# A change to a kernel

A Trainium2 kernel in raw Bass. Each change is traced through the code before it is run; then its result is given, and at the end why.

## The inputs

The reference program's inputs, by name, type and shape:

~~~text
x: float32 [16, 128, 256]
ctx_1024: float32 [16, 128, 256]
g_xattn: float32 [1]
g_ffn: float32 [1]
L0_xattn_wq: float32 [256, 256]
L0_xattn_bq: float32 [256]
L0_xattn_wk: float32 [256, 256]
L0_xattn_bk: float32 [256]
L0_xattn_wv: float32 [256, 256]
L0_xattn_bv: float32 [256]
L0_xattn_wo: float32 [256, 256]
L0_xattn_bo: float32 [256]
L0_ffn_ln_gamma: float32 [256]
L0_ffn_ln_beta: float32 [256]
L0_ffn_Wr: float32 [8, 256]
L0_ffn_W12: float32 [8, 2048, 256]
L0_ffn_W3: float32 [8, 256, 1024]
~~~

## The kernel

This version passes the check below. Parts that the changes do not touch are left out, as marked.

~~~python
from contextlib import ExitStack
import concourse.bass as bass
from concourse import mybir
F32 = mybir.dt.float32
F32R = mybir.dt.float32r
BF16 = mybir.dt.bfloat16
F16 = mybir.dt.float16
I32 = mybir.dt.int32
U32 = mybir.dt.uint32
ALU = mybir.AluOpType
ACT = mybir.ActivationFunctionType
AX_X = mybir.AxisListType.X
P = 128
SEQS, T, D = 16, 128, 256
H, HD = 16, 16
DC = D // P
SB = 2
XCUT = (0, 2, 6, 11, 16)
NSB = SEQS // SB
# ... lines 20 to 22 left out
E, K, FF = 8, 2, 1024
TOKENS = SEQS * T
CAP = -(-(-(-TOKENS * K * 5 // 4)) // E)
# ... lines 26 to 35 left out
EPS = 1e-5
# ... lines 37 to 41 left out
def gated_block(nc, x, ctxT, gates, biases, wqT, wkT, wvT, woT, bo, gamma, beta, wrT, w12T, w3T, out):
    with ExitStack() as top:
        def sem(name):
            return top.enter_context(nc.semaphore(name))
        def sb(stack, name, shape, dt):
            return stack.enter_context(nc.sbuf_tensor(name, shape, dt))
        buf = nc.dram_tensor("expert_rows", (E * CAP, ROW), F32).ap()
        ident32 = sb(top, "ident32", [P, P], F32)
# ... lines 50 to 53 left out
        pa = ExitStack()
        kM = [sb(pa, f"kM{i}", [P, 2, H, SB * T], F32R) for i in range(2)]
        x_all = sb(pa, "x_all", [P, SEQS * D], F32)
        st_all = sb(pa, "st_all", [P, SEQS, 6], F32)
        mv_all = sb(pa, "mv_all", [P, SEQS, 2], F32)
        rs_all = sb(pa, "rs_all", [P, SEQS], F32)
        ve_all = sb(pa, "ve_all", [P, SEQS], F32)
# ... lines 61 to 93 left out
        before = sb(pa, "before", [P, P], BF16)
# ... lines 95 to 98 left out
        tokid = sb(pa, "tokid", [P, SEQS], I32)
        padrow = sb(pa, "padrow", [P, ROW], F32)
        zrow = sb(pa, "zrow", [P, D], F32)
        mhalf = sb(pa, "mhalf", [P, SEQS], F32)
# ... lines 103 to 105 left out
        mv2 = sb(pa, "mv2", [P, SB, 2], F32)
        lnv = sb(pa, "lnv", [P, SB], F32)
        lnr = sb(pa, "lnr", [P, SB], F32)
        lgc = sb(pa, "lgc", [P, SB, E], F32)
        lgs = sb(pa, "lgs", [P, SB, E], F32)
        lex = sb(pa, "lex", [P, SB, E], F32)
        lsm = sb(pa, "lsm", [P, SB], F32)
        lse = sb(pa, "lse", [P, SB], F32)
        lrc = sb(pa, "lrc", [P, SB], F32)
# ... lines 115 to 121 stand in the diff
        seen_add = sb(pa, "seen_add", [P, E], F32)
        late = sb(pa, "late", [P, SB, E], F32)
# ... lines 124 to 130 stand in the diff
        flagf = sb(pa, "flagf", [P, 1], F32)
        lower = sb(pa, "lower", [P, E, E], F32)
        many_l = sb(pa, "many_l", [P, E, E], F32)
        pastf = sb(pa, "pastf", [P, E], F32)
        slotu = [sb(pa, f"slotu{i}", [P, K * SB], U32) for i in range(2)]
        pa.close()
        pc = top
        wh0 = sb(pc, "wh0", [P, NU, UNIT], F32R)
# ... lines 139 to 143 left out
        hH = [sb(pc, f"hH{c}", [P, FT, w], F32R) for c, (_, w) in enumerate(CHUNKS)]
        hL = [sb(pc, f"hL{c}", [P, FT, w], F32R) for c, (_, w) in enumerate(CHUNKS)]
# ... lines 146 to 149 left out
        bank = [top.enter_context(nc.psum_tensor(f"bank{i}", [P, 512], F32)) for i in range(8)]
        S, Tb, O = bank[0:2], bank[2:4], bank[4:6]
        Xo, Xp = bank[6], bank[7]
        K0, Q0 = bank[4:6]
        Gb, Ub, Yb, Xc = bank[0:2], bank[2:4], bank[4:6], bank[6:8]
        ld_x = [sem(f"ld_x{i}") for i in range(len(XCUT) - 1)]
        ld_ctx = [sem(f"ld_ctx{i}") for i in range(2)]
        ld_wq, ld_wk, ld_wv, ld_wo, ld_wr = (sem(n) for n in ("ld_wq", "ld_wk", "ld_wv", "ld_wo", "ld_wr"))
        ld_b, ld_g, ld_c = sem("ld_b"), sem("ld_g"), sem("ld_c")
        ld_pad, st_x2 = sem("ld_pad"), sem("st_x2")
        ld_st = [sem(f"ld_st{i}") for i in range(2)]
        ld_rows = [sem(f"ld_rows{i}") for i in range(2)]
        ld_rows_rest = sem("ld_rows_rest")
        const_mem, pool_chain = sem("const_mem"), sem("pool_chain")
        pad_ok, ident_ok, const_ok, bias_ok = sem("pad_ok"), sem("ident_ok"), sem("const_ok"), sem("bias_ok")
        gates_ok, pool_ln1, pool_xbo = sem("gates_ok"), sem("pool_ln1"), sem("pool_xbo")
        dve_st, dve_mv1, dve_xn1 = sem("dve_st"), sem("dve_mv1"), sem("dve_xn1")
        pool_xc, pool_xn1 = sem("pool_xc"), sem("pool_xn1")
        pe_xT, act_xT, pe_q, act_q, pe_k, act_kT = (sem(n) for n in ("pe_xT", "act_xT", "pe_q", "act_q", "pe_k", "act_kT"))
        act_q32, act_k32, pool_kl, pool_ql = (sem(n) for n in ("act_q32", "act_k32", "pool_kl", "pool_ql"))
        km_zero, ld_km = [sem("km_zero0"), sem("km_zero1")], [sem("ld_km0"), sem("ld_km1")]
        pe_v, pe_bo, dve_bo, act_vf, act_v1, pool_vr, act_v2, pool_v3 = (sem(n) for n in ("pe_v", "pe_bo", "dve_bo", "act_vf", "act_v1", "pool_vr", "act_v2", "pool_v3"))
# ... lines 172 to 177 stand in the diff
        pool_sent = sem("pool_sent")
        dve_lgs, dve_mem, dve_wp, pe_rk, dve_rk, dve_idx = (sem(n) for n in ("dve_lgs", "dve_mem", "dve_wp", "pe_rk", "dve_rk", "dve_idx"))
        scattered = [sem(f"scattered{i}") for i in range(2)]
        pe_cnt, dve_cnt, flag_ok = sem("pe_cnt"), sem("dve_cnt"), sem("flag_ok")
        act_wh, dve_wl = sem("act_wh"), sem("dve_wl")
        pe_bT, act_bh, dve_bl = sem("pe_bT"), sem("act_bh"), sem("dve_bl")
        pe_gu, act_sil, dve_h, act_hh, dve_hl = (sem(n) for n in ("pe_gu", "act_sil", "dve_h", "act_hh", "dve_hl"))
        dve_passed, pool_passed = sem("dve_passed"), sem("pool_passed")
        pe_out, dve_ysc = sem("pe_out"), sem("dve_ysc")
        added, added2, expert_added = sem("added"), sem("added2"), sem("expert_added")
# ... lines 188 to 193 stand in the diff
            return ((flags >> e) & 1) > 0
        def x_tile(i):
            return x_all[:, bass.ds(i * D, D)]
        block = top.enter_context(nc.Block())
        @block.sync
        def _(sp):
            def load_x(s):
                a, b = XCUT[s], XCUT[s + 1]
# ... lines 202 to 226 left out
            def pad(experts):
                for e in experts:
                    sp.dma_start(buf[e * CAP:(e + 1) * CAP, :].rearrange("(j p) w -> p j w", p=P),
                                 padrow[:, :].unsqueeze(1).to_broadcast([P, CT, ROW])).then_inc(ld_pad, 16)
# ... lines 231 to 263 left out
            def load_weights(e, par, pieces):
                for k in pieces:
                    u = NU * e + k
                    s = (par + k) % 2
                    sp.wait_ge(act_wh, 4 * (u - 1))
                    sp.wait_ge(dve_wl, 4 * (u - 1))
                    if k < DC:
                        sp.dma_start(stage[s][:, :], w12T[e, k * P:(k + 1) * P, :] if isinstance(e, int)
                                     else w12T[bass.ds(e, 1), k * P:(k + 1) * P, :].rearrange("a p f -> p (a f)"))\
                          .then_inc(ld_st[s], 16)
                    else:
                        sp.dma_start(stage[s][:, :].rearrange("p (f d) -> p f d", d=D),
# ... lines 276 to 287 stand in the diff
                if not (isinstance(e, int) and e < 2):
                    sp.wait_ge(expert_added, e - 1)
                load_rows(e, par)
                load_weights(e, par, (2,))
            fetch(1, 1)
            with sp.Fori(1, E // 2) as i:
                fetch(2 * i, 0)
                fetch(2 * i + 1, 1)
        @block.gpsimd
        def _(pool):
# ... lines 298 to 302 left out
            pool.memset(ident32[:, :], 0.0).then_inc(const_mem, 1)
# ... lines 304 to 312 left out
            pool.affine_select(out=ident32[:, :], in_=ident32[:, :], compare_op=ALU.not_equal, fill=1.0, base=0,
# ... lines 314 to 321 left out
            def rstd1(a, b):
                pool.wait_ge(dve_mv1, b)
                then(pool.tensor_scalar(ve_all[:, a:b], mv_all[:, a:b, 1], EPS, None, ALU.add))
                pool.tensor_tensor(rs_all[:, a:b], ve_all[:, a:b], mhalf[:, a:b], ALU.pow).then_inc(pool_ln1, 1)
# ... lines 326 to 333 left out
            pool.tensor_scalar(bq4[:, :], bqkv[:, 0, :], HD ** -0.5, None, ALU.mult).then_inc(bias_ok, 1)
# ... lines 335 to 347 left out
            then(pool.iota(tokid[:, :], pattern=[[P, SEQS]], base=0, channel_multiplier=1))
# ... lines 349 to 359 left out
            def residual(n, par, prev1):
                if prev1:
                    pool.wait_ge(dve_x2, SB * n - SB)
                pool.tensor_tensor(xbo[par][:, :, :], x_all[:, bass.ds(n * SB * D, SB * D)].rearrange("p (i d) -> p i d", d=D),
                                   tbo[:, :].unsqueeze(1).to_broadcast([P, SB, D]), ALU.add).then_inc(pool_xbo, 1)
            def normalize_inputs(n):
                pool.wait_ge(pe_xT, n)
                seqs = bass.ds(n * SB, SB)
                pool.tensor_tensor(xn1[:, :, :], x_all[:, bass.ds(n * SB * D, SB * D)].rearrange("p (i d) -> p i d", d=D),
                                   mv_all[:, seqs, 0].unsqueeze(2).to_broadcast([P, SB, D]), ALU.subtract).then_inc(pool_xc, 1)
                pool.wait_ge(pool_xc, n - 1)
                pool.tensor_tensor(xn1[:, :, :], xn1[:, :, :], rs_all[:, seqs].unsqueeze(2).to_broadcast([P, SB, D]), ALU.mult)\
                    .then_inc(pool_xn1, 1)
            def norm2(m, j):
                i = SB * m + j
                pool.wait_ge(dve_mv2, i + 1).then_inc(pool_passed, 1)
                pool.tensor_scalar(lnv[:, j:j + 1], mv2[:, j, 1:2], 1.0 + EPS, EPS * EPS, ALU.mult, ALU.add).then_inc(pool_rs2, 1)
                pool.wait_ge(pool_rs2, 2 * i + 1)
                pool.tensor_tensor(lnr[:, j:j + 1], lnv[:, j:j + 1], mhalf[:, 0:1], ALU.pow).then_inc(pool_rs2, 1)
            def normalize2(m, mpar, j, reuse):
                i = SB * m + j
                if j == 0 and reuse is not None:
                    pool.wait_ge(scattered[mpar], 16 * K * SB * reuse)
                r = xr[mpar][:, j, 0:D]
                pool.tensor_tensor(r, x_tile(i), mv2[:, j, 0:1].to_broadcast([P, D]), ALU.subtract).then_inc(pool_xg, 1)
                pool.wait_ge(pool_rs2, 2 * i + 2)
                pool.wait_ge(pool_xg, 3 * i + 1)
                pool.tensor_tensor(r, r, lnr[:, j:j + 1].to_broadcast([P, D]), ALU.mult).then_inc(pool_xg, 1)
                pool.wait_ge(pool_xg, 3 * i + 2)
                pool.tensor_tensor(r, r, gab[:, :], ALU.mult).then_inc(pool_xg, 1)
                pool.wait_ge(pool_xg, 3 * i + 3)
                pool.tensor_tensor(r, r, beb[:, :], ALU.add).then_inc(pool_xr, 1)
            def token_numbers(m, mpar):
                if isinstance(m, int) and m == NSB - 1:
                    pool.wait_ge(dve_xr, SB).then_inc(pool_passed, 1)
                pool.tensor_copy(xr[mpar][:, :, D + E:ROW].bitcast(I32), tokid[:, bass.ds(m * SB, SB)].unsqueeze(2)).then_inc(pool_tok, 1)
            def dispatch(m, mpar):
                pool.wait_ge(pool_tok, m + 1).then_inc(pool_passed, 1)
                pool.wait_ge(dve_wp, m + 1).then_inc(pool_passed, 1)
                pool.wait_ge(dve_idx, m + 1).then_inc(pool_passed, 1)
                for r in range(K):
                    for j in range(SB):
                        c = r * SB + j
                        pool.indirect_dma_start(out=buf, out_offset=bass.IndirectOffsetOnAxis(slotu[mpar][:, c:c + 1], 0),
                                                in_=xr[mpar][:, j, :], in_offset=None, bounds_check=E * CAP - 1,
                                                oob_is_err=False).then_inc(scattered[mpar], 16)
            def body(n, par, prev1, prev2, cur, nxt, nxt2, reuse):
                if cur:
                    values_third(n, par)
                    residual(n, par, prev1)
                if nxt:
                    keys_low(n + 1)
                if prev1:
                    norm2(n - 1, 0)
                    if cur:
                        normalize2(n - 1, 1 - par, 0, reuse)
                if nxt2:
                    normalize_inputs(n + 2)
                if nxt:
                    queries_low(n + 1, 1 - par)
                if prev1:
                    norm2(n - 1, 1)
                    if cur:
                        normalize2(n - 1, 1 - par, 1, reuse)
                if nxt:
                    values_rest(n + 1, 1 - par)
                if prev2 and cur:
                    token_numbers(n - 2, par)
                    dispatch(n - 2, par)
# ... lines 429 to 431 left out
            then(pool.tensor_scalar(tbo[:, :], bob[:, :], tg[:, 0:1], None, ALU.mult))
# ... lines 433 to 435 left out
            body(0, 0, False, False, True, True, True, None)
            rstd1(XCUT[2], SEQS)
            body(1, 1, True, False, True, True, True, None)
            pool.wait_ge(ld_pad, 16 * (E + 1))
            body(2, 0, True, True, True, True, True, None)
            body(3, 1, True, True, True, True, True, 1)
            with pool.Fori(2, NSB // 2 - 1) as i:
                body(2 * i, 0, True, True, True, True, True, i - 1)
# ... lines 444 to 450 stand in the diff
            dispatch(NSB - 1, 1)
            pool.memset(lnv[:, :], 1.0).then_inc(pool_sent, 1)
            pool.wait_ge(st_x2, 16 * NSB)
            pool.wait_ge(flag_ok, 2)
            flags = pool.value_load(flag[0:1, 0:1], min_val=0, max_val=2 ** E - 1)
            def add_tile(e, par, c, done):
                pool.wait_ge(dve_ysc, CT * e + c + 1).then_inc(pool_passed, 1)
                pool.indirect_dma_start(out=out, out_offset=bass.IndirectOffsetOnAxis(rows[par][:, c, D + E:ROW].bitcast(U32), 0),
                                        in_=ysc[par][:, c, :], in_offset=None, bounds_check=TOKENS + P - 1,
                                        oob_is_err=True, compute_op=ALU.add).then_inc(done, 16)
# ... lines 461 to 482 left out
        def _(act):
# ... lines 484 to 491 left out
            def input_columns(n):
                act.wait_ge(pe_xT, n + 1)
                act.activation(xT[:, :, :], Xp[:, :].rearrange("p (c t) -> p c t", c=DC), ACT.Copy).then_inc(act_xT, 1)
# ... lines 495 to 534 left out
            def high_probs(G, g, early):
# ... lines 536 to 538 left out
                act.activation(pT[g % 2][:, 0, :, :], Tb[g % 2][:, :].rearrange("p (h t) -> p h t", h=GH), ACT.Copy, scale=PSCALE).then_inc(act_hi, 1)
            def body(n, par, prev1, prev2, cur, nxt):
                for g in range(NG):
                    G = NG * n + g
                    if (cur and g >= 2) or (prev1 and g < 2):
                        high_probs(G - 2, g % 2, not prev1 and g < 4)
                    if g == 0 and prev1:
                        output_columns(SB * (n - 1), Xo)
                    if g == 7 and nxt:
                        values(n + 1, Xp)
                    if g == 2 and prev2:
                        x2_columns(n - 2, Xo)
                    if g == 3 and nxt:
                        keys(n + 1, Xp, True)
                    if cur:
                        exps(G, g, not prev1 and g < 2)
                    if g == 7 and nxt:
                        values1(n + 1, 1 - par)
                    if g == 4 and prev2:
                        exps_of_logits(n - 2)
                    if g == 4 and prev1:
                        output_columns(SB * (n - 1) + 1, Xo)
                    if g == 4 and nxt:
                        queries(n + 1, 1 - par, Xp, True)
                    if g == 0 and nxt:
                        input_columns(n + 1)
                    if g == 1 and prev1 and cur:
                        values2(n, par)
# ... lines 567 to 571 left out
            values(0, Xo)
# ... lines 573 to 575 left out
            act.activation(kM[1][:, 1, :, :].rearrange("p h (a t) -> p (h a) t", t=P),
                           ident32[:, :].unsqueeze(1).to_broadcast([P, 2 * H, P]), ACT.Copy, scale=0.0).then_inc(km_zero[1], 1)
            values2(0, 0)
            body(0, 0, False, False, True, True)
            body(1, 1, True, False, True, True)
            with act.Fori(1, NSB // 2 - 1) as i:
                body(2 * i, 0, True, True, True, True)
                body(2 * i + 1, 1, True, True, True, True)
            body(NSB - 2, 0, True, True, True, True)
            body(NSB - 1, 1, True, True, True, False)
            for g in range(2):
                high_probs(NG * NSB - 2 + g, g, False)
                if g == 0:
                    output_columns(SEQS - 2, Xp)
            x2_columns(NSB - 2, Xo)
            output_columns(SEQS - 1, Xp)
            exps_of_logits(NSB - 2)
            x2_columns(NSB - 1, Xp)
# ... lines 594 to 663 left out
        def _(dve):
# ... lines 665 to 672 left out
            def normalize_inputs(n):
                if not (isinstance(n, int) and n == 0):
                    dve.wait_ge(pe_xT, n)
                for j in range(SB):
                    i = SB * n + j
                    dve.tensor_scalar(xn1[:, j, :], x_tile(i), mv_all[:, bass.ds(i, 1), 0], rs_all[:, bass.ds(i, 1)],
                                      ALU.subtract, ALU.mult).then_inc(dve_xn1, 1)
            def stats2(m, j):
                i = SB * m + j
                dve.wait_ge(dve_x2, i + 1)
# ... lines 683 to 692 stand in the diff
                dve.scalar_tensor_tensor(r, x_tile(i), mv2[:, j, 0:1], gab[:, :], ALU.subtract, ALU.mult).then_inc(dve_xg, 1)
                dve.wait_ge(dve_xg, j + 1)
                dve.scalar_tensor_tensor(r, r, lnr[:, j:j + 1], beb[:, :], ALU.mult, ALU.add).then_inc(dve_xr, 1)
            def clip_logits(m, bank):
                dve.wait_ge(pe_lg, m + 1)
                dve.tensor_scalar(lgc[:, :, :], bank[:, 0:SB * E].rearrange("p (j e) -> p j e", e=E), -CLAMP, CLAMP, ALU.max, ALU.min)\
                   .then_inc(dve_lg, 1)
            def sort_logits(m):
                dve.wait_ge(dve_lg, m + 1).then_inc(dve_passed, 1)
                for j in range(SB):
# ... lines 703 to 709 stand in the diff
                dve.wait_ge(act_ex, m + 1)
                dve.tensor_reduce(lsm[:, :], lex[:, :, :], AX_X, ALU.add).then_inc(dve_r, 1)
            def guard_sum(m):
                dve.wait_ge(dve_r, R_CHAIN * m + 1)
                dve.tensor_scalar(lse[:, :], lsm[:, :], 1e-12, None, ALU.add).then_inc(dve_r, 1)
            def invert_sum(m):
                dve.wait_ge(dve_r, R_CHAIN * m + 2)
                dve.reciprocal(lrc[:, :], lse[:, :]).then_inc(dve_r, 1)
            def expert_probs(m):
# ... lines 719 to 737 stand in the diff
                dve.tensor_scalar(xr[mpar][:, :, D:D + E], prob[:, :, :], tg[:, 1:2], None, ALU.mult).then_inc(dve_wp, 1)
            def shifted_logits(m, bank):
                clip_logits(m, bank)
                sort_logits(m)
                shift_logits(m)
            def all_probs(m, mpar):
                sum_exps(m)
                guard_sum(m)
                invert_sum(m)
                expert_probs(m)
# ... lines 748 to 772 stand in the diff
                   .then_inc(dve_max, 1)
            def low_probs(G, g):
                dve.wait_ge(act_hi, G + 1)
                dve.scalar_tensor_tensor(pT[g % 2][:, 1, :, :], Tb[g % 2][:, :].rearrange("p (h t) -> p h t", h=GH), PSCALE,
                                         pT[g % 2][:, 0, :, :], ALU.mult, ALU.subtract).then_inc(dve_lo, 1)
            def heads_out(kk, k, early):
                ob = O[k % 2][:, 0:8 * VW].rearrange("p (h w) -> p h w", w=VW)
                dve.wait_ge(pe_pv, 2 * kk + 2)
                if not early:
                    dve.wait_ge(dve_on, kk)
                dve.tensor_reduce(osum[:, :, :], ob[:, :, 0:3 * HD].rearrange("p h (c d) -> p h d c", d=HD), AX_X, ALU.add)\
# ... lines 784 to 788 left out
            def heads_scale(kk, k, seq_before):
                if k % 2 == 0 and seq_before is not None:
                    dve.wait_ge(pe_oT, seq_before + 1)
                dve.tensor_tensor(oN[:, (k % 2) * P:(k % 2 + 1) * P].rearrange("p (h d) -> p h d", d=HD), osum[:, :, :],
                                  orec[:, :].unsqueeze(2).to_broadcast([P, 8, HD]), ALU.mult).then_inc(dve_on, 1)
            def gated(n, par, b, bank):
# ... lines 795 to 797 left out
                dve.scalar_tensor_tensor(x_tile(i), bank[:, 0:D], tg[:, 0:1], xbo[par][:, b, :], ALU.mult, ALU.add).then_inc(dve_x2, 1)
            def body(half, par, prev1, prev2, prev3, cur, nxt):
                n = 2 * half + par
                HPS = 2 * SB
                for g in range(NG):
                    G = NG * n + g
                    routed = n - 2 if prev2 else None
                    if g in (2, 6) and prev1:
                        gated(n - 1, 1 - par, g // 4, Xo)
                    if g == 4 and prev2:
                        clip_logits(routed, Xo)
                    elif g == 5 and prev2:
                        sum_exps(routed)
                    elif g == 6 and prev2:
                        sort_experts(routed)
                    if cur:
                        largest(G, g)
                    if g == 4 and prev2:
# ... lines 816 to 823 stand in the diff
                        invert_sum(routed)
                    elif g == 6 and prev2:
                        pick_experts(routed)
                    if g < 2 and cur and not prev1:
                        stats1(*XCUT[2 + g:4 + g])
                    if g in (1, 3) and prev1:
                        k = 2 + g // 2
# ... lines 831 to 836 left out
                    if g == 5 and prev2:
                        expert_probs(routed)
                    if (cur and g >= 2) or (prev1 and g < 2):
                        low_probs(G - 2, g % 2)
                    if g == 6 and prev2:
                        members(routed)
                        gate_columns(routed, par)
                    if g in (2, 6) and prev1:
                        stats2(n - 1, g // 4)
                    if g == 7 and prev2:
                        slots(routed, par, Xo)
            def zero_keys(par, part, half):
                dve.tensor_scalar(kM[par][:, part, half * H // 2:(half + 1) * H // 2, :].rearrange("p h (a t) -> p (h a) t", t=P),
                                  ident32[:, :].unsqueeze(1).to_broadcast([P, H, P]), 0.0, None, ALU.mult).then_inc(km_zero[par], 1)
# ... lines 851 to 865 left out
            dve.tensor_tensor(bob[:, :], bob[:, :], Tb[0][:, 0:D], ALU.add).then_inc(dve_bo, 1)
            dve.wait_ge(const_ok, CONSTS)
            dve.wait_ge(gates_ok, 1)
            body(0, 0, False, False, False, True, True)
            body(0, 1, True, False, False, True, True)
            body(1, 0, True, True, False, True, True)
            body(1, 1, True, True, True, True, True)
            with dve.Fori(2, NSB // 2 - 1) as i:
                body(i, 0, True, True, True, True, True)
                body(i, 1, True, True, True, True, True)
            body(NSB // 2 - 1, 0, True, True, True, True, True)
            body(NSB // 2 - 1, 1, True, True, True, True, False)
            halves = 2 * SEQS
            low_probs(NG * NSB - 2, 0)
            heads_out(halves - 2, 2, False)
            heads_scale(halves - 2, 2, SEQS - 2)
            low_probs(NG * NSB - 1, 1)
            gated(NSB - 1, 1, 0, Xp)
# ... lines 884 to 901 stand in the diff
            dve.tensor_tensor(many_e[:, :], many[:, :], two_e[:, :], ALU.mult).then_inc(dve_cnt, 1)
            dve.wait_ge(dve_cnt, 2)
            dve.tensor_reduce(flagf[:, :], many_e[:, :], AX_X, ALU.add).then_inc(dve_cnt, 1)
            dve.wait_ge(dve_cnt, 3)
            dve.tensor_copy(flag[:, :], flagf[:, :]).then_inc(flag_ok, 1)
            dve.tensor_tensor(many_l[:, :, :], many[:, :].unsqueeze(1).to_broadcast([P, E, E]), lower[:, :, :], ALU.mult).then_inc(dve_cnt, 1)
            dve.wait_ge(dve_cnt, 4)
            dve.tensor_reduce(pastf[:, :], many_l[:, :, :], AX_X, ALU.add).then_inc(dve_cnt, 1)
# ... lines 910 to 939 left out
            def steps(i, par, c, last, first):
                e = 2 * i + par
                w = CHUNKS[c][1]
                for f in range(FT + 1):
                    j = c * FT + f
                    if f < FT:
# ... lines 946 to 949 left out
                        dve.tensor_tensor(hF[j % 2][:, 0:w], sil[j % 2][:, 0:w], Ub[j % 2][:, 0:w], ALU.mult).then_inc(dve_h, 1)
# ... lines 951 to 957 left out
            def weigh(e, par, t, first):
# ... lines 959 to 961 left out
                dve.tensor_scalar(ysc[par][:, t, :], Yb[(par + t) % 2][:, 0:D], rows[par][:, t, bass.ds(D + e, 1)], None, ALU.mult)\
# ... lines 963 to 997 left out
        def _(pe):
            def input_columns(n, first, second):
# ... lines 1000 to 1005 left out
                for c in range(DC):
                    for j in range(SB):
                        ins = nc.tensor.transpose(Xp[:, (c * SB + j) * T:(c * SB + j + 1) * T], xn1[:, j, c * P:(c + 1) * P], ident32[:, :])
                ins.then_inc(pe_xT, 1)
            def queries(n, bank):
                pe.wait_ge(act_xT, n + 1)
                if bank is Xp:
# ... lines 1013 to 1018 left out
            def keys(n, par, bank, use):
                pe.wait_ge(ld_ctx[par], 16 * use)
                if bank is Xp:
# ... lines 1022 to 1033 left out
            def x2_columns(m, mpar, bank):
                if isinstance(m, int) and m == NSB - 1:
                    pe.wait_ge(dve_xr, SB)
                else:
                    pe.wait_ge(pool_xr, SB * m + SB)
                for c in range(DC):
                    for j in range(SB):
                        ins = nc.tensor.transpose(bank[:, (c * SB + j) * T:(c * SB + j + 1) * T], xr[mpar][:, j, c * P:(c + 1) * P], ident32[:, :])
# ... lines 1042 to 1049 left out
            def ranks(m, bank):
                pe.wait_ge(dve_mem, m + 1)
                rk = bank[:, 0:SB * E].rearrange("p (j e) -> p j e", e=E)
                nc.tensor.matmul(rk, before[:, :], member[:, :, :], start=True, stop=False)
                for j in range(1, SB):
                    nc.tensor.matmul(rk[:, j:SB, :], onesb[:, :], member[:, 0:SB - j, :], start=False, stop=False)
                nc.tensor.matmul(rk, onesb[:, :], seen[:, :].unsqueeze(1).to_broadcast([P, SB, E]), start=False, stop=True)\
                    .then_inc(pe_rk, 1)
# ... lines 1058 to 1071 left out
            def prob_columns(G, g, early):
# ... lines 1073 to 1077 left out
                for h in range(GH):
                    ins = nc.tensor.transpose(Tb[g % 2][:, h * T:(h + 1) * T], p32[g % 2][:, h, :], ident32[:, :])
                ins.then_inc(pe_t, 1)
            def weigh_values(G, g, n, par, early):
# ... lines 1082 to 1087 left out
                for h in range(GH):
                    o = ((g % 2) * GH + h) * VW
                    for s in range(2):
                        ins = nc.tensor.matmul(O[k % 2][:, o:o + VW], pT[g % 2][:, s, h, :], V3[par][:, b, GH * hq + h, :],
                                               start=(s == 0), stop=(s == 1))
                ins.then_inc(pe_pv, 1)
            def output_columns(i, bank):
                pe.wait_ge(dve_on, 2 * i + 2)
                for c in range(DC):
                    ins = nc.tensor.transpose(bank[:, c * T:(c + 1) * T], oN[:, c * P:(c + 1) * P], ident32[:, :])
# ... lines 1098 to 1103 left out
            def body(n, par, prev1, prev2, prev3, cur, nxt, use):
                for g in range(NG):
# ... lines 1106 to 1108 left out
                    if g == 7 and prev2:
                        pe.wait_ge(dve_x2, SB * n)
                        ranks(n - 2, Xo)
                    if (cur and g >= 2) or (prev1 and g < 2):
                        prob_columns(G - 2, g % 2, not prev1 and g < 4)
                    if nxt:
                        if g == 2:
                            keys(n + 1, 1 - par, Xp, use)
                        elif g == 4:
                            queries(n + 1, Xp)
                        elif g == 6:
                            pe.wait_ge(act_q32, DC * (n + 2))
                            values(n + 1, 1 - par, Xp)
                    if g == 1 and prev1:
                        project_out(SB * (n - 1), Xo)
                    elif g == 2 and prev2:
                        pe.wait_ge(dve_x2, SB * (n - 1) + 1)
                        x2_columns(n - 2, par, Xo)
                    elif g == 3 and prev2:
                        logits(n - 2, Xo)
                    elif g == 4 and prev1:
                        if prev2:
                            pe.wait_ge(dve_lg, n - 1)
                        else:
                            pe.wait_ge(dve_x2, SB * (n - 1) + 1)
                        output_columns(SB * (n - 1) + 1, Xo)
                    elif g == 5 and prev1:
                        project_out(SB * (n - 1) + 1, Xo)
                    if g == 0 and nxt:
                        input_columns(n + 1, False, not prev1)
                    if cur and g >= 3:
                        weigh_values(G - 3, g - 3, n, par, not prev1 and g < 7)
                    elif prev1 and g < 3:
# ... lines 1142 to 1153 stand in the diff
            input_columns(0, True, False)
            pe.wait_ge(ld_wv, 16)
            values(0, 0, Xo)
            pe.wait_ge(ld_wq, 16)
            queries(0, Q0)
            pe.wait_ge(ld_wo, 16)
            pe.wait_ge(ld_b, 16)
            for c in range(DC):
# ... lines 1162 to 1167 stand in the diff
            body(2, 0, True, True, False, True, True, 2)
            body(3, 1, True, True, True, True, True, 3)
            with pe.Fori(2, NSB // 2 - 1) as i:
                body(2 * i, 0, True, True, True, True, True, i + 1)
                body(2 * i + 1, 1, True, True, True, True, True, i + 2)
            body(NSB - 2, 0, True, True, True, True, True, NSB // 2)
            body(NSB - 1, 1, True, True, True, True, False, None)
            first, second = SEQS - 2, SEQS - 1
            G = NG * NSB
            prob_columns(G - 2, 0, False)
            pe.wait_ge(act_vf, NSB)
            output_columns(first, Xp)
            weigh_values(G - 3, NG - 3, NSB - 1, 1, False)
# ... lines 1181 to 1197 stand in the diff
            pe.wait_ge(dve_idx, NSB)
            nc.tensor.matmul(Xo[:, 0:E], onesb[:, :], seen[:, :], start=True, stop=True).then_inc(pe_cnt, 1)
            def rows_columns(e, par, use, a):
                if a == 0:
                    pe.wait_ge(ld_rows[par], 16 * use)
                c, d = a // 2, a % 2
                o, w = CHUNKS[c]
                if isinstance(e, int) and e == 0 and a < 2:
                    pe.wait_ge(dve_cnt, 1)
                else:
                    pe.wait_ge(dve_bl, 4 * e + a - 1)
                for t in range(w // P):
                    ins = nc.tensor.transpose(Xc[a % 2][:, t * P:(t + 1) * P], rows[par][:, o // P + t, d * P:(d + 1) * P], ident32[:, :])
                ins.then_inc(pe_bT, 1)
            def three(out_ap, parts, start, stop):
                (ah, al), (bh, bl) = parts
# ... lines 1214 to 1221 stand in the diff
                e = 2 * i + par
                o, w = CHUNKS[c]
                for f in range(FT):
                    j = c * FT + f
                    if f == 0:
                        pe.wait_ge(dve_bl, 4 * e + 2 * c + 2)
                    if not first or j >= 2:
                        pe.wait_ge(dve_h, 16 * e + j - 1)
# ... lines 1230 to 1286 left out
def kernel(**inputs):
# ... lines 1288 to 1314 left out
    return r.results[0]["out_tokens"][:TOKENS].reshape(SEQS, T, D)
~~~

## The check

Each version is built for the chip and then run in the instruction-level simulator with its race detector on. The run must end, and the outputs must be finite and agree with the reference within bounds. A version can fail by a data race, a semaphore race, a deadlock, NaN or inf, wrong values, a read of memory that it has not written, or a refusal by the build. The simulator fills memory that was never written with NaN and refuses most reads of bytes that still belong to an earlier tile.

## Change 1, to the kernel above

~~~diff
--- before.py
+++ after.py
@@ -115,7 +115,6 @@
         prob = sb(pa, "prob", [P, SB, E], F32)
         top8 = sb(pa, "top8", [P, SB, 8], F32)
         topi = sb(pa, "topi", [P, SB, 8], U32)
-        ixf = sb(pa, "ixf", [P, K, SB], F32)
         pick = sb(pa, "pick", [P, K, SB, E], F32)
         member = sb(pa, "member", [P, SB, E], BF16)
         seen = sb(pa, "seen", [P, E], BF16)
@@ -124,7 +123,6 @@
         slot0 = sb(pa, "slot0", [P, SB, E], F32)
         slot = sb(pa, "slot", [P, SB, E], F32)
         pslot = sb(pa, "pslot", [P, K, SB, E], F32)
-        slotf = sb(pa, "slotf", [P, K, SB], F32)
         two_e = sb(pa, "two_e", [P, E], F32)
         many = sb(pa, "many", [P, E], F32)
         many_e = sb(pa, "many_e", [P, E], F32)
@@ -172,6 +170,7 @@
         pe_s, dve_max, act_exp = (sem(n) for n in ("pe_s", "dve_max", "act_exp"))
         pe_t, act_hi, dve_lo, pe_pv, dve_os, dve_rec, dve_on = (sem(n) for n in ("pe_t", "act_hi", "dve_lo", "pe_pv", "dve_os", "dve_rec", "dve_on"))
         pe_oT, act_oT, pe_y, dve_x2 = (sem(n) for n in ("pe_oT", "act_oT", "pe_y", "dve_x2"))
+        dve_rs2 = sem("dve_rs2")
         dve_st2, dve_mv2, pool_rs2, pool_xg, pool_xr, dve_xg, dve_xr, pool_tok = (sem(n) for n in (
             "dve_st2", "dve_mv2", "pool_rs2", "pool_xg", "pool_xr", "dve_xg", "dve_xr", "pool_tok"))
         pe_x2T, act_x2T, pe_lg, dve_lg, dve_r, dve_c, act_ex = (sem(n) for n in ("pe_x2T", "act_x2T", "pe_lg", "dve_lg", "dve_r", "dve_c", "act_ex"))
@@ -188,6 +187,8 @@
         xrows = x.rearrange("(i p) d -> p i d", p=P)
         xv = x_all[:, :].rearrange("p (i d) -> p i d", d=D)
         R_CHAIN = 4
+        C_CHAIN = 3
+        R_SLOT = 5
         PIECES = 12
         QW = UNIT // 4
         def more_rows(flags, e):
@@ -276,12 +277,12 @@
                                      w3_piece(e) if isinstance(e, int)
                                      else w3T[bass.ds(e, 1), :, :].rearrange("a (f p) d -> p (a f) d", p=P))\
                           .then_inc(ld_st[s], 16)
-            load_weights(0, 0, (2,))
             for s in range(2):
                 sp.wait_ge(scattered[s], 16 * K * SEQS // 2)
             for (o, w), done in zip(CHUNKS, (ld_rows[0], ld_rows_rest)):
                 if o > 0:
                     sp.wait_ge(ld_rows[0], 16)
+                    load_weights(0, 0, (2,))
                 sp.dma_start(rows[0][:, o // P:(o + w) // P, :], buf[o:o + w, :].rearrange("(c p) w -> p c w", p=P)).then_inc(done, 16)
             def fetch(e, par):
                 load_weights(e, par, (0, 1))
@@ -444,7 +445,6 @@
                 body(2 * i + 1, 1, True, True, True, True, True, i)
             body(NSB - 2, 0, True, True, True, True, False, NSB // 2 - 2)
             body(NSB - 1, 1, True, True, True, False, False, NSB // 2 - 1)
-            body(NSB, 0, True, True, False, False, False, None)
             token_numbers(NSB - 2, 0)
             token_numbers(NSB - 1, 1)
             dispatch(NSB - 2, 0)
@@ -683,10 +683,17 @@
                 dve.bn_stats(st2[:, j, :], x_tile(i)).then_inc(dve_st2, 1)
                 dve.wait_ge(dve_st2, i + 1).then_inc(dve_passed, 1)
                 dve.bn_aggr(mv2[:, j, :], st2[:, j, :]).then_inc(dve_mv2, 1)
+            def rstd2(j):
+                i = SB * (NSB - 1) + j
+                dve.wait_ge(pool_xr, SB * (NSB - 1))
+                dve.wait_ge(dve_mv2, i + 1)
+                dve.tensor_scalar(lnv[:, j:j + 1], mv2[:, j, 1:2], 1.0 + EPS, EPS * EPS, ALU.mult, ALU.add).then_inc(dve_rs2, 1)
+                dve.wait_ge(dve_rs2, 2 * j + 1)
+                dve.tensor_scalar(lnr[:, j:j + 1], lnv[:, j:j + 1], -0.5, None, ALU.pow).then_inc(dve_rs2, 1)
             def normalize2(j):
                 m, mpar = NSB - 1, (NSB - 1) % 2
                 i = SB * m + j
-                dve.wait_ge(pool_rs2, 2 * i + 2)
+                dve.wait_ge(dve_rs2, 2 * j + 2)
                 if j == 0:
                     dve.wait_ge(scattered[mpar], 16 * K * SB * (m // 2))
                 r = xr[mpar][:, j, 0:D]
@@ -703,7 +710,7 @@
                     ins = dve.max(top8[:, j, :], lgc[:, j, :])
                 ins.then_inc(dve_c, 1)
             def shift_logits(m):
-                dve.wait_ge(dve_c, R_CHAIN * m + 1)
+                dve.wait_ge(dve_c, C_CHAIN * m + 1)
                 dve.tensor_tensor(lgs[:, :, :], lgc[:, :, :], top8[:, :, 0:1].to_broadcast([P, SB, E]), ALU.subtract)\
                    .then_inc(dve_lgs, 1)
             def sum_exps(m):
@@ -719,19 +726,16 @@
                 dve.wait_ge(dve_r, R_CHAIN * m + 3)
                 dve.tensor_tensor(prob[:, :, :], lex[:, :, :], lrc[:, :].unsqueeze(2).to_broadcast([P, SB, E]), ALU.mult).then_inc(dve_r, 1)
             def sort_experts(m):
-                dve.wait_ge(dve_c, R_CHAIN * m + 1).then_inc(dve_passed, 1)
+                dve.wait_ge(dve_c, C_CHAIN * m + 1).then_inc(dve_passed, 1)
                 for j in range(SB):
                     ins = dve.max_index(topi[:, j, :], top8[:, j, :], lgc[:, j, :])
                 ins.then_inc(dve_c, 1)
-            def chosen_numbers(m):
-                dve.wait_ge(dve_c, R_CHAIN * m + 2)
-                dve.tensor_copy(ixf[:, :, :], topi[:, :, 0:K].rearrange("p j r -> p r j")).then_inc(dve_c, 1)
             def pick_experts(m):
-                dve.wait_ge(dve_c, R_CHAIN * m + 3)
+                dve.wait_ge(dve_c, C_CHAIN * m + 2)
                 dve.tensor_tensor(pick[:, :, :, :], iota8[:, :].unsqueeze(1).unsqueeze(1).to_broadcast([P, K, SB, E]),
-                                  ixf[:, :, :].unsqueeze(3).to_broadcast([P, K, SB, E]), ALU.is_equal).then_inc(dve_c, 1)
+                                  topi[:, :, 0:K].rearrange("p j r -> p r j").unsqueeze(3).to_broadcast([P, K, SB, E]), ALU.is_equal).then_inc(dve_c, 1)
             def members(m):
-                dve.wait_ge(dve_c, R_CHAIN * m + 4)
+                dve.wait_ge(dve_c, C_CHAIN * m + 3)
                 dve.tensor_tensor(member[:, :, :], pick[:, 0, :, :], pick[:, 1, :, :], ALU.add).then_inc(dve_mem, 1)
             def gate_columns(m, mpar):
                 dve.wait_ge(dve_r, R_CHAIN * m + 4)
@@ -748,25 +752,28 @@
                 gate_columns(m, mpar)
             def choose_experts(m):
                 sort_experts(m)
-                chosen_numbers(m)
                 pick_experts(m)
                 members(m)
-            def slots(m, mpar, bank):
+            def slots(m, mpar, bank, probs_between=False):
                 dve.wait_ge(pe_rk, m + 1)
                 rk = bank[:, 0:SB * E].rearrange("p (j e) -> p j e", e=E)
                 dve.tensor_scalar(late[:, :, :], rk, float(CAP), LATE, ALU.is_ge, ALU.mult).then_inc(dve_rk, 1)
                 dve.tensor_tensor(slot0[:, :, :], rk, ebase[:, :].unsqueeze(1).to_broadcast([P, SB, E]), ALU.add).then_inc(dve_rk, 1)
                 dve.tensor_reduce(seen_add[:, :], member[:, :, :].rearrange("p j e -> p e j"), AX_X, ALU.add).then_inc(dve_rk, 1)
-                dve.wait_ge(dve_rk, 6 * m + 3)
+                if probs_between:
+                    invert_sum(m)
+                dve.wait_ge(dve_rk, R_SLOT * m + 3)
                 dve.tensor_tensor(slot[:, :, :], slot0[:, :, :], late[:, :, :], ALU.add).then_inc(dve_rk, 1)
                 dve.tensor_tensor(seen[:, :], seen[:, :], seen_add[:, :], ALU.add)
-                dve.wait_ge(dve_rk, 6 * m + 4)
+                if probs_between:
+                    expert_probs(m)
+                dve.wait_ge(dve_rk, R_SLOT * m + 4)
                 dve.tensor_tensor(pslot[:, :, :, :], pick[:, :, :, :], slot[:, :, :].unsqueeze(1).to_broadcast([P, K, SB, E]), ALU.mult)\
                    .then_inc(dve_rk, 1)
-                dve.wait_ge(dve_rk, 6 * m + 5)
-                dve.tensor_reduce(slotf[:, :, :], pslot[:, :, :, :], AX_X, ALU.add).then_inc(dve_rk, 1)
-                dve.wait_ge(dve_rk, 6 * m + 6)
-                dve.tensor_copy(slotu[mpar][:, :], slotf[:, :, :].rearrange("p r j -> p (r j)")).then_inc(dve_idx, 1)
+                if probs_between:
+                    gate_columns(m, mpar)
+                dve.wait_ge(dve_rk, R_SLOT * m + 5)
+                dve.tensor_reduce(slotu[mpar][:, :].rearrange("p (r j) -> p r j", j=SB), pslot[:, :, :, :], AX_X, ALU.add).then_inc(dve_idx, 1)
             def largest(G, g):
                 dve.wait_ge(pe_s, G + 1)
                 dve.tensor_reduce(nm[g % 2][:, :], S[g % 2][:, :].rearrange("p (h t) -> p h t", t=T), AX_X, ALU.max, negate=True)\
@@ -816,8 +823,6 @@
                         sort_logits(routed)
                     elif g == 5 and prev2:
                         guard_sum(routed)
-                    elif g == 6 and prev2:
-                        chosen_numbers(routed)
                     if g == 4 and prev2:
                         shift_logits(routed)
                     elif g == 5 and prev2:
@@ -884,18 +889,21 @@
             heads_out(halves - 1, 3, False)
             heads_scale(halves - 1, 3, None)
             stats2(NSB - 1, 0)
+            rstd2(0)
             shifted_logits(NSB - 2, Xo)
             choose_experts(NSB - 2)
             gated(NSB - 1, 1, 1, Xp)
             stats2(NSB - 1, 1)
             normalize2(0)
+            rstd2(1)
+            normalize2(1)
             all_probs(NSB - 2, 0)
-            normalize2(1)
             slots(NSB - 2, 0, Xo)
             shifted_logits(NSB - 1, Xp)
             choose_experts(NSB - 1)
-            all_probs(NSB - 1, 1)
-            slots(NSB - 1, 1, Xp)
+            sum_exps(NSB - 1)
+            guard_sum(NSB - 1)
+            slots(NSB - 1, 1, Xp, True)
             dve.wait_ge(pe_cnt, 1)
             dve.tensor_scalar(many[:, :], Xo[:, 0:E], float(CHUNKS[0][1]), None, ALU.is_gt).then_inc(dve_cnt, 1)
             dve.wait_ge(dve_cnt, 1)
@@ -1142,12 +1150,15 @@
                         weigh_values(G - 3, NG + g - 3, n - 1, 1 - par, False)
                     if g == 0 and prev1:
                         if prev3:
-                            pe.wait_ge(dve_rk, 6 * (n - 3) + 2)
+                            pe.wait_ge(dve_rk, 5 * (n - 3) + 2)
                         elif prev2:
                             pe.wait_ge(dve_x2, SB * (n - 1))
                         else:
                             pe.wait_ge(act_vf, 1)
                         output_columns(SB * (n - 1), Xo)
+            def keep_running(bank, n):
+                for _ in range(n):
+                    nc.tensor.transpose(bank[:, 0:P], ident32[:, :], ident32[:, :])
             pe.wait_ge(ident_ok, 1)
             pe.wait_ge(ld_wk, 16)
             keys(0, 0, K0, 1)
@@ -1162,6 +1173,7 @@
                 ins = nc.tensor.matmul(Tb[0][:, 0:D], bqkv[:, 2, c:c + 1].to_broadcast([P, P]), wo[:, c, :], start=(c == 0), stop=(c == DC - 1))
             ins.then_inc(pe_bo, 1)
             pe.wait_ge(const_ok, CONSTS)
+            keep_running(Tb[1], 28)
             body(0, 0, False, False, False, True, True, 1)
             pe.wait_ge(ld_wr, 16)
             body(1, 1, True, False, False, True, True, 2)
@@ -1181,17 +1193,18 @@
             prob_columns(G - 1, 1, False)
             project_out(first, Xp)
             weigh_values(G - 2, NG - 2, NSB - 1, 1, False)
-            pe.wait_ge(dve_rk, 6 * (NSB - 3) + 2)
+            pe.wait_ge(dve_rk, 5 * (NSB - 3) + 2)
             x2_columns(NSB - 2, 0, Xo)
             weigh_values(G - 1, NG - 1, NSB - 1, 1, False)
             logits(NSB - 2, Xo)
             pe.wait_ge(dve_x2, first + 1)
             output_columns(second, Xp)
             project_out(second, Xp)
+            pe.wait_ge(dve_lg, NSB - 1)
+            ranks(NSB - 2, Xo)
+            keep_running(O[0], 22)
             pe.wait_ge(dve_x2, second + 1)
             x2_columns(NSB - 1, 1, Xp)
-            pe.wait_ge(dve_lg, NSB - 1)
-            ranks(NSB - 2, Xo)
             logits(NSB - 1, Xp)
             pe.wait_ge(dve_lg, NSB)
             ranks(NSB - 1, Xp)
@@ -1214,8 +1227,12 @@
                 nc.tensor.matmul(out_ap, ah, bh, start=start, stop=False)
                 nc.tensor.matmul(out_ap, ah, bl, start=False, stop=False)
                 return nc.tensor.matmul(out_ap, al, bh, start=False, stop=stop)
+            for s in range(2):
+                pe.wait_ge(scattered[s], 16 * K * SEQS // 2)
+            keep_running(O[0], 22)
             for a in range(2):
                 rows_columns(0, 0, 1, a)
+            keep_running(O[0], 10)
             pe.wait_ge(flag_ok, 1)
             flags = pe.value_load(flag[0:1, 0:1], min_val=0, max_val=2 ** E - 1)
             def up(i, par, c, first):
~~~

### Trace

1. Hunks in order:
- SBUF: `ixf` and `slotf` go (16 bytes per partition each), and later `pa` tensors shift slightly.
- Semaphore `dve_rs2`; constants `C_CHAIN = 3`, `R_SLOT = 5`.
- SP: piece 2 of expert 0 moves between the two row loads.
- Pool: `body(NSB, 0, True, True, False, ...)` goes.
- DVE: `rstd2` writes `lnv` and `lnr`; `normalize2` waits on `dve_rs2`.
- DVE: `dve_c` waits are renumbered, `chosen_numbers` goes, and `pick_experts` reads `topi` (U32).
- DVE: `slots` is renumbered, reduces straight into `slotu` (U32), and gets `probs_between`.
- DVE tail: reordered.
- PE: waits become 5*(n-3)+2; `keep_running` writes `Tb[1]` (bank 3) and `O[0]` (bank 4); `ranks(NSB-2, Xo)` moves up; `scattered` waits are added.

2. Removed Pool body, n=8. With `cur` false it ran only `norm2(7,0)` and `norm2(7,1)`: waits on `dve_mv2` 15 and 16, and four `pool_rs2` increments. `dispatch` and `token_numbers` need `prev2 and cur`, so they were not in it. The printed reader of `pool_rs2` 30 and 32 was DVE `normalize2`, now on `dve_rs2`. Pool's own last wait is `2 * i + 2` with i=13, that is 28, reached by `norm2(6,1)`.

3. Does `token_numbers(6,0)` now run too early over `xr[0]`? Pool body 7 passed `scattered[0]` >= 16*4*3 = 192 in `normalize2(6, ...)`, so dispatches 0, 2 and 4 are finished. `token_numbers(7,1)` still waits `dve_xr` 2, and DVE waits `scattered[1]` 192 first. Both are ordered.

4. Does `rstd2` race Pool on `lnv`/`lnr`? `pool.wait`-side readers are `norm2(6,j)` and the `lnr` multiply of `normalize2(6,j)`. DVE waits `pool_xr` >= 14, which follows the multiply through `pool_xg`. To reach 14, Pool needs `dve_mv2` 14, which DVE gives in body 7 at g=6. No cycle. Pool's later `memset(lnv, 1.0)` follows `token_numbers(7)`, whose `dve_xr` 2 follows both `dve_rs2` waits, so the DVE reads are complete.

5. `dve_rs2` by hand: `rstd2(0)` waits 1 and ends at 2; `normalize2(0)` waits 2. `rstd2(1)` waits 3 and ends at 4; `normalize2(1)` waits 4. `lnv` is made after `dve_mv2` 15 or 16. The `pow` has immediate -0.5 on SBUF fp32, with a positive input var*(1+EPS)+EPS². Finite. All same-engine reads have waits, which the Trainium skill's VectorE page requires because the DRAIN does not protect them.

6. `stats2(7,0)` writes `mv2` before `rstd2`'s wait. It stands where it stood, and Pool's stream up to `normalize2(6,1)` is unchanged, so the diff opens nothing there; the lines of `gated` that may order it are left out.

7. `dve_c`: sort_logits, sort_experts and pick_experts give 3 per block. Waits are 3m+1, 3m+2, 3m+3: m=0: 1, 2, 3; m=4: 13, 14, 15; m=7: 22, 23, 24. The increments match.

8. `pick_experts` operand: `topi[:, :, 0:K]` as p r j with E broadcast has steps 1, 8, 0, giving three free dims beside the partition, as many as the pattern form carries. U32 converts on load to fp32; indices 0 to 7 are exact. `max_index` completion is covered by the 3m+2 wait.

9. `dve_rk`: late, slot0, seen_add give 5m+1..3; slot gives 5m+4; pslot 5m+5. The next block starts at 5(m+1)+1. PE's 5*(n-3)+2 marks both reads of `rk` complete: n=3: 2; n=7: 22; tail with NSB-3=5: 27. Exact.

10. Direct reduce to `slotu`: the view "p (r j) -> p r j" keeps column r*SB+j, as `dispatch` indexes it. The sum has one nonzero term, held in fp32 before output conversion; values are integers (LATE's value is not printed, but the former copy converted the same sum). Would a builder precision check refuse a U32 result? It is 4 bytes wide and no printed rule says so; a small risk stays. Old DMA readers of `slotu[1]` are past by `scattered[1]` 192; those of `slotu[0]` by Pool's wait, then `pool_xr`, PE `x2_columns` and `pe_lg`.

11. `probs_between` at m=7: sum and guard give `dve_r` 29 and 30; invert waits 30, expert_probs waits 31, gate_columns waits 32. `dve_wp` becomes 8. Pool's dispatch waits both `dve_wp` 8 and `dve_idx` 8. Closed. `lex` is overwritten by ACT only after `dve_lgs` 8, which follows all_probs(6).

12. PE tail. Moved `ranks(6, Xo)` waits `dve_lg` 7 and `dve_mem` 7. DVE reaches members(6) needing `pe_lg` 7, from `logits(6)` printed earlier on PE, and needing nothing after ranks. `x2_columns(7)` waits `dve_xr` 2, whose DVE path needs `pool_xr` 14 and `scattered[1]` 192 (dispatch 5, `dve_idx` 6). No cycle. `member` is rewritten for m=7 only after slots(6) saw `pe_rk` 7. `ranks(7)` reads `seen` after `dve_mem` 8; slots(7) rewrites it after `pe_rk` 8.

13. `keep_running(O[0], 22)`: does DVE still read bank 4? The last reader is `heads_out(30, 2)`. `output_columns(15)` waited `dve_on` 32, given after that reduce. Half 31 uses `O[1]`. Closed. The later two runs meet no reader before the expert phase; they precede PE's own `Yb` writes in queue order, and the Trainium skill's TensorE page has matmuls complete in program order.

14. `keep_running(Tb[1], 28)` before body 0: printed preparatory work uses `Tb[0]`, `K0`, `Q0`, `Xo`, `Xp`. The first consumer of `Tb[1]` follows `pe_t`. `ident_ok` precedes it, output is fp32, and 128 columns fit a bank. Lines 1162 to 1167 show only `Tb[0]`.

15. PE's added `scattered` waits of 256: four dispatches of 4 DMAs per parity give 16*16 = 256. Dispatch 7 needs `dve_idx` 8, hence `pe_rk` 8, issued before. No cycle with `pe_cnt`.

16. SP move. Capacity is 640, so the second chunk has o > 0 and piece 2 is issued once. It waits `act_wh` and `dve_wl` >= 4, which formerly gated even the first row load, so those arrive without rows. It now waits `scattered` and `ld_rows[0]`, neither needing piece 2: the scatters rest on DVE work before the expert lines. The stage slot is written later than before, which is safe. The split code is in omitted lines.

17. Shift of `pa` tensors: `pc` reuses that space, and sizes are left out, so exact overlap cannot be formed. The shift is a few tens of bytes.

18. Ranking: no certain fault was met. Remaining doubts are the U32 reduce and hidden aliasing. The riskiest new access is DVE writing `lnv`/`lnr` beside Pool, closed by `dve.wait_ge(pool_xr, SB * (NSB - 1))`. The version is expected to pass.

Verdict before the run: it passes the check (chance of passing: 80 in 100).

### Result

The version was refused by the build.

~~~text
ValueError: Not accumulating in float32! This might be a precision bug. Fix or silence `with nc.allow_low_precision(reason=...):`
  line 663, in gated_block: @block.vector
  line 876, in _: body(1, 0, True, True, False, True, True)
  line 852, in body: slots(routed, par, Xo)
  line 776, in slots: dve.tensor_reduce(slotu[mpar][:, :].rearrange("p (r j) -> p r j", j=SB), pslot[:, :, :, :], AX_X, ALU.add).then_inc(dve_idx, 1)
~~~

## Trying a fix

Step 10 named the risk: the builder refuses the `tensor_reduce` of `pslot` because its output `slotu[mpar]` is U32 and not float32. This repair supplies an F32 sum and a separate conversion: `slotf` and the copy return, with six `dve_rk` increments per block, so PE's waits need factor 6 too.

~~~diff
--- before.py
+++ after.py
@@ -124,4 +124,5 @@
         slot = sb(pa, "slot", [P, SB, E], F32)
         pslot = sb(pa, "pslot", [P, K, SB, E], F32)
+        slotf = sb(pa, "slotf", [P, K, SB], F32)
         two_e = sb(pa, "two_e", [P, E], F32)
         many = sb(pa, "many", [P, E], F32)
@@ -189,5 +190,5 @@
         R_CHAIN = 4
         C_CHAIN = 3
-        R_SLOT = 5
+        R_SLOT = 6
         PIECES = 12
         QW = UNIT // 4
@@ -774,5 +775,7 @@
                     gate_columns(m, mpar)
                 dve.wait_ge(dve_rk, R_SLOT * m + 5)
-                dve.tensor_reduce(slotu[mpar][:, :].rearrange("p (r j) -> p r j", j=SB), pslot[:, :, :, :], AX_X, ALU.add).then_inc(dve_idx, 1)
+                dve.tensor_reduce(slotf[:, :, :], pslot[:, :, :, :], AX_X, ALU.add).then_inc(dve_rk, 1)
+                dve.wait_ge(dve_rk, R_SLOT * m + 6)
+                dve.tensor_copy(slotu[mpar][:, :], slotf[:, :, :].rearrange("p r j -> p (r j)")).then_inc(dve_idx, 1)
             def largest(G, g):
                 dve.wait_ge(pe_s, G + 1)
@@ -1151,5 +1154,5 @@
                     if g == 0 and prev1:
                         if prev3:
-                            pe.wait_ge(dve_rk, 5 * (n - 3) + 2)
+                            pe.wait_ge(dve_rk, 6 * (n - 3) + 2)
                         elif prev2:
                             pe.wait_ge(dve_x2, SB * (n - 1))
@@ -1194,5 +1197,5 @@
             project_out(first, Xp)
             weigh_values(G - 2, NG - 2, NSB - 1, 1, False)
-            pe.wait_ge(dve_rk, 5 * (NSB - 3) + 2)
+            pe.wait_ge(dve_rk, 6 * (NSB - 3) + 2)
             x2_columns(NSB - 2, 0, Xo)
             weigh_values(G - 1, NG - 1, NSB - 1, 1, False)
~~~

The sum now lands in F32 `slotf`, and `tensor_copy` converts it after the wait for `6 * m + 6`, as in the passing kernel. The counts agree on both engines, and `slotf` costs only 16 bytes per partition again. The builder had already accepted the call in `pick_experts` with U32 `topi`. What remains is anything the refusal hid: the DVE `pow`, the reordered tail, the extra transposes and left-out waits. A pass is likely. Chance of passing: 80 in 100.

The patched version was refused by the build.

~~~text
DOES NOT COMPILE: (TensorScalarPtr: I-3541)Source Kernel "kernel:"File "kernel.py",line 693 [INTERNAL_ERROR] [NCC_IXCG864] ISA check failed
 6# 0x000055D026B4559B in bin/walrus_driver
[cut]
~~~

### A second try, on top of the first

The first fault is gone: the builder no longer refuses `slotu`, and the code generator now refuses another instruction that it hid. The message names line 693, a `TensorScalarPtr`, and "ISA check failed"; the field at fault is not given and the tail is cut. Counting from the first message's line 776 back through the diff, plus the restored `slotf` line, 693 is the DVE `tensor_scalar` with `ALU.pow` in `rstd2`. Both affine steps of the passing kernel's `pow` run on Pool as `tensor_tensor` with `mhalf`; likely DVE cannot take `pow`. The change moved it there. This repair supplies `lnr` by Pool's proven form. DVE keeps making `lnv`; Pool waits `dve_rs2` and raises `pool_rs2` from 28 to 29 and 30, which `normalize2` awaits.

~~~diff
--- before.py
+++ after.py
@@ -447,4 +447,7 @@
             body(NSB - 2, 0, True, True, True, True, False, NSB // 2 - 2)
             body(NSB - 1, 1, True, True, True, False, False, NSB // 2 - 1)
+            for j in range(SB):
+                pool.wait_ge(dve_rs2, j + 1).then_inc(pool_passed, 1)
+                pool.tensor_tensor(lnr[:, j:j + 1], lnv[:, j:j + 1], mhalf[:, 0:1], ALU.pow).then_inc(pool_rs2, 1)
             token_numbers(NSB - 2, 0)
             token_numbers(NSB - 1, 1)
@@ -690,10 +693,8 @@
                 dve.wait_ge(dve_mv2, i + 1)
                 dve.tensor_scalar(lnv[:, j:j + 1], mv2[:, j, 1:2], 1.0 + EPS, EPS * EPS, ALU.mult, ALU.add).then_inc(dve_rs2, 1)
-                dve.wait_ge(dve_rs2, 2 * j + 1)
-                dve.tensor_scalar(lnr[:, j:j + 1], lnv[:, j:j + 1], -0.5, None, ALU.pow).then_inc(dve_rs2, 1)
             def normalize2(j):
                 m, mpar = NSB - 1, (NSB - 1) % 2
                 i = SB * m + j
-                dve.wait_ge(dve_rs2, 2 * j + 2)
+                dve.wait_ge(pool_rs2, 2 * SB * m + j + 1)
                 if j == 0:
                     dve.wait_ge(scattered[mpar], 16 * K * SB * (m // 2))
~~~

No `pow` stays on DVE. `rstd2(0)` gives `dve_rs2` 1, Pool gives `pool_rs2` 29, `normalize2(0)` runs, then 2 and 30 follow alike. Neither `rstd2` call needs dispatch 6, so no cycle forms, and `pool_passed` gets back the two increments lost with the removed body. This is the first build past code generation's first refusal, so the reordered tail, the extra transposes and left-out waits remain untested; a later fault may still show. Chance of passing: 77 in 100.

The patched version passed the check.

The run confirms that the version builds and passes with `slotf` restored and `pow` on Pool; it was not run on a chip. The patch cures both refusals. It gives up the direct reduce into `slotu` and the fully DVE-side `rstd2`; the rest of the change stays. In the second cause, "Both affine steps of the passing kernel's `pow` run on Pool as `tensor_tensor` with `mhalf`" is wrong: the affine step is a `tensor_scalar`, and only the `pow` has that form.

## Why change 1 failed

Two rules decide the case. The first comes from the builder's message: an add reduction whose output is not float32 is refused unless it stands under `nc.allow_low_precision(reason=...)`, and a 4-byte width does not satisfy it. Before the change the sum went to `slotf`, an `F32` tensor, and `tensor_copy` alone made the `U32` value. The arithmetic was exact either way: `pick` matches one expert per choice, so at most one of the eight summands is not zero, and such a sum is exact in fp32.

The second rule shows only once the first refusal is gone. The code generator's ISA check does not accept the DVE `tensor_scalar` with `ALU.pow` and the immediate -0.5. The message does not say which field it rejects, so the runs do not tell whether `pow` in another DVE form would build. Before the change, `norm2` kept this `pow` on Pool, as a `tensor_tensor` with `mhalf`, and that form builds.

On a chip. The build refuses this version, so no program exists and nothing reaches a chip.

The trace in hindsight. Step 10 asks "Would a builder precision check refuse a U32 result?" and closes with "It is 4 bytes wide and no printed rule says so; a small risk stays". It thus let the absence of a printed rule make the risk look small, and took width for the criterion. The printed reductions of the passing kernel with a visible `ALU.add` output, such as `lsm`, `seen_add`, `flagf` and `pastf`, all write `F32`, and the conversion to integer was left to `tensor_copy`. Step 18 listed the reduce as a doubt but forecast a pass.

Step 5 went wrong as well, and without a doubt. It judged the `pow` by its input and result and concluded "Finite", but did not ask whether the engine takes the operation. The printed `pow` calls of the passing kernel, in `rstd1` and `norm2`, are both on Pool, so the move brought in a form that no printed line had shown to build.

The recounts of `dve_c` and `dve_r` in steps 7 and 11 and of `scattered` in step 15 hold, and those counts stand in the patched version. The counts of `dve_rk` and `dve_rs2` were consistent too, but the patched version replaces them.

To carry over. When a change folds a cast into an add reduction, compare the declared dtype of the new output with float32, whatever its width; if it differs, expect this builder to refuse it even where the sum is exact, unless the line stands under `nc.allow_low_precision(reason=...)`, which the message offers. When a change moves an operation to another engine, look for a printed use of that operation in that form on that engine; where there is none, count the move as a risk of its own.
